# A change to a kernel

A Trainium2 kernel in raw Bass. Each change is traced through the code before it is run; then its result is given, and at the end why.

## The inputs

From the reference program:

~~~python
kernel_name = 'mk_flamingo_gated_d2_seqx_r4_040c79'
~~~

The reference program's inputs, by name, type and shape:

~~~text
x: float32 [2, 1024, 256]
ctx_768: float32 [2, 154, 192]
g_xattn: float32 [2]
g_ffn: float32 [2]
L0_xattn_Wq: float32 [256, 1024]
L0_xattn_Wk: float32 [192, 1024]
L0_xattn_Wv: float32 [192, 1024]
L0_xattn_Wo: float32 [1024, 256]
L0_xattn_bo: float32 [256]
L0_ffn_W1: float32 [8, 256, 1024]
L0_ffn_b1: float32 [8, 1024]
L0_ffn_W2: float32 [8, 512, 256]
L0_ffn_b2: float32 [8, 256]
L0_ffn_Wr: float32 [256, 8]
L0_ffn_br: float32 [8]
L1_xattn_Wq: float32 [256, 1024]
L1_xattn_Wk: float32 [192, 1024]
L1_xattn_Wv: float32 [192, 1024]
L1_xattn_Wout: float32 [1024, 256]
L1_xattn_bout: float32 [256]
L1_ffn_cn_w1: float32 [256, 256]
L1_ffn_cn_b1: float32 [256]
L1_ffn_cn_w2: float32 [256, 128]
L1_ffn_cn_b2: float32 [128]
L1_ffn_cn_w3: float32 [128, 64]
L1_ffn_cn_b3: float32 [64]
L1_ffn_cn_w4: float32 [64, 1]
L1_ffn_cn_b4: float32 [1]
L1_ffn_gc_w1: float32 [256, 128]
L1_ffn_gc_b1: float32 [128]
L1_ffn_gc_w2: float32 [128, 64]
L1_ffn_gc_b2: float32 [64]
L1_ffn_gc_w3: float32 [64, 1]
L1_ffn_gc_b3: float32 [1]
L1_ffn_adaptive_range: float32 [1]
~~~

## The kernel

This version passes the check below. Parts that the changes do not touch are left out, as marked.

~~~python
from contextlib import ExitStack
import numpy as np
import concourse.bass as bass
from concourse import mybir
F32 = mybir.dt.float32
F32R = mybir.dt.float32r
U32 = mybir.dt.uint32
ALU = mybir.AluOpType
ACT = mybir.ActivationFunctionType
AX = mybir.AxisListType
P = 128
EPS = 1e-5
class Attention:
    def __init__(self, index, heads_per_step, keys, remainder_width, scale, bodies):
        self.index = index
# ... lines 16 to 26 left out
def flamingo(nc, t_in, out):
    B, S, D = t_in["x"].shape
    T = B * S
    NT = T // P
    DK = D // P
    _, NKEY, DC = t_in["ctx_768"].shape
    CK = DC // 2
    KEYS = B * NKEY
    INNER = t_in["L0_xattn_Wq"].shape[1]
    NC = INNER // P
    E, _, H2 = t_in["L0_ffn_W1"].shape
    H = H2 // 2
# ... lines 39 to 45 left out
    STEPS = 4 * NT
    TOP = 2
    SLOTS = (TOP * T + E * (P - 1)) // P
    assert SLOTS % 2 == 1
    with ExitStack() as ctx:
        def sb(name, shape, dt=F32):
            return ctx.enter_context(nc.sbuf_tensor(name, shape, dt))
        sems = {}
        def sem(name):
            if name not in sems:
                sems[name] = ctx.enter_context(nc.semaphore(name))
            return sems[name]
        banks = ctx.enter_context(nc.psum_tensor("banks", [P, 8, 512], F32))
        x = sb("x", [P, NT, D])
        ident = sb("ident", [P, P])
        gates = sb("gates", [P, 4])
        stats = sb("stats", [P, NT, 6])
        mean_var = sb("mean_var", [P, NT, 2])
        moments = sb("moments", [P, 4, 2])
        loop_stats = sb("loop_stats", [P, 4, 6])
        zero_eps = sb("zero_eps", [P, 2])
        table = sb("table", [P, 3])
        minus_half = sb("minus_half", [P, NT])
        rstd = sb("rstd", [P, NT])
        xn = sb("xn", [P, D])
        x_biased = sb("x_biased", [P, 2, D])
        xT = sb("xT", [P, 2, DK, P])
# ... lines 73 to 81 stand in the diff
            with ExitStack() as place:
                if offset:
                    place.enter_context(nc.sbuf_tensor("before_" + "_".join(shapes), [P, offset], F32))
# ... lines 85 to 90 stand in the diff
            def __init__(self, name, size):
                self.buffer, self.at = sb(name, [P, size]), 0
            def part(self, n, pattern="p n -> p n", rows=P, dt=F32, **dims):
                view = self.buffer[0:rows, self.at:self.at + n]
                self.at += n
                if dt != F32:
                    view = view.bitcast(dt)
                return view.rearrange(pattern, **dims) if dims else view
        A_SIZE = 2 * NC * 308 + 2 * NC * 3 * P + 6 * 640 + 4 * NC * P
        Wo_high, = split_parts(NC * KW, Wo_high=[P, NC, D])
        K_high, = split_parts(2 * NC * 308 + NC * 3 * P, K_high=[P, NC, KW])
        oT0_high, = split_parts(A_SIZE - 2 * NC * P, oT0_high=[P, 2, NC, P])
        q_high, q_low = split_parts(A_SIZE - 4 * NC * P, q_high=[P, 2, NC, P], q_low=[P, 2, NC, P])
        reg_a = Region("region_a", A_SIZE)
        K0 = reg_a.part(2 * NC * 308, "p (b c n) -> p b c n", b=2, c=NC)
        V = reg_a.part(2 * NC * 3 * P, "p (b c i n) -> p b c i n", b=2, c=NC, i=3)
        probs = reg_a.part(2 * 640, "p (r n) -> p r n", r=2)
        normed = reg_a.part(2 * 640, "p (r n) -> p r n", r=2)
        probsT = reg_a.part(2 * 640, "p (r n) -> p r n", r=2)
        q = reg_a.part(2 * NC * P, "p (r c n) -> p r c n", r=2, c=NC)
        oT = reg_a.part(2 * NC * P, "p (r c n) -> p r c n", r=2, c=NC)
        ctx_rem = oT.rearrange("p r c n -> p (r c n)")[0:CK, 0:4 * P].rearrange("p (k b n) -> p k b n", k=2, b=2)
        ctx_rows = probsT.rearrange("p r n -> p (r n)")[:, 0:3 * DC].rearrange("p (r d) -> p r d", r=3)
        K1 = K0.rearrange("p b c n -> p (b c n)")[:, 0:NC * KW].rearrange("p (c n) -> p c n", c=NC)
        reg_a.at = 0
        b1 = reg_a.part(E * H2, "p (e n) -> p e n", e=E)
        W2 = reg_a.part(E * HK * D, "p (e k n) -> p e k n", e=E, k=HK)
        b2 = reg_a.part(E * D, "p (e n) -> p e n", e=E)
        reg_a.at = 0
        h1T = reg_a.part(NB * 2 * BLK, "p (j m n) -> p j m n", j=NB, m=2)
        h2T = reg_a.part(NB * BLK, "p (j n) -> p j n", j=NB)
        h3T = reg_a.part(NB * BLK, "p (j n) -> p j n", j=NB)
# ... lines 123 to 128 stand in the diff
        reg_b = Region("region_b", 8704)
        Wk = reg_b.part(2 * INNER, "p (k n) -> p k n", rows=CK, k=2)
        Wv = reg_b.part(2 * INNER, "p (k n) -> p k n", rows=CK, k=2)
        Wq = reg_b.part(DK * INNER, "p (k n) -> p k n", k=DK)
        Wo = reg_b.part(NC * D, "p (c n) -> p c n", c=NC)
        reg_b.at = 0
        xn_all = reg_b.part(NT * D, "p (t d) -> p t d", t=NT)
        xg = reg_b.part(2 * D, "p (r d) -> p r d", r=2)
        xgT = reg_b.part(2 * D, "p (r k n) -> p r k n", r=2, k=DK)
        y_slot = reg_b.part(2 * D, "p (r d) -> p r d", r=2)
        a_act = reg_b.part(2 * H, "p (r n) -> p r n", r=2)
        g_act = reg_b.part(2 * H, "p (r n) -> p r n", r=2)
        xeT = reg_b.buffer[:, reg_b.at - 4 * H:reg_b.at - 4 * H + 4 * D].rearrange("p (r k n) -> p r k n", r=4, k=DK)
        actT = reg_b.part(2 * H, "p (r k n) -> p r k n", r=2, k=HK)
        F16 = mybir.dt.float16
        reg_b.at = NT * D
        in_row = reg_b.part(TOP * NT * P // 2, "p (q m) -> p q m", dt=F16, q=TOP * NT)
        numbered = reg_b.part(TOP * NT * SLOTS // 2, "p (q j) -> p q j", dt=F16, q=TOP * NT)
        in_tile = reg_b.part(TOP * NT * SLOTS, "p (q j) -> p q j", q=TOP * NT)
        reg_b.at = 6 * INNER + NC * D
        iota_s = reg_b.part(SLOTS)
        slot_start = reg_b.part(SLOTS)
        iota_row = reg_b.part(P)
        token_id = reg_b.part(NT)
        iota_row16 = reg_b.part(P // 2, dt=F16)
        at = [0]
        def late(n, pattern="p n -> p n", rows=P, **dims):
            view = w1_region[0:rows, at[0]:at[0] + n]
# ... lines 157 to 163 stand in the diff
        cb1, cb2, cb3, cb4 = late(2), late(1), late(1, rows=64), late(1)
        gw1 = late(DK * 128, "p (k n) -> p k n", k=DK)
        gw2, gw3 = late(64), late(1, rows=64)
        gb1, gb2, gb3 = late(1), late(1, rows=64), late(1)
        reach = late(1)
        gw3_wide = late(P, rows=64)
        mean_sb = late(4, "p (k b) -> p k b", k=DK)
        g1, g2, g3 = late(2), late(2, rows=64), late(2)
        half_b4, half_gb3 = late(1), late(1)
        slope = late(2)
        level = late(4, "p (q b) -> p q b", q=2)
        level_part = late(2)
        block_sum = late(DK * NB, "p (k j) -> p k j", k=DK)
        mean_sum = late(4, "p (k b) -> p k b", k=DK)
# ... lines 178 to 184 stand in the diff
        top = sb("top", [P, NT, 8])
        top_at = sb("top_at", [P, NT, 8], U32)
        top_atf = sb("top_atf", [P, NT, TOP])
        chosen = sb("chosen", [P, TOP, NT, E])
        either = sb("either", [P, NT, E])
        totals = sb("totals", [P, NT, E])
        upto = sb("upto", [P, NT, E])
        place = sb("place", [P, NT, E])
        place_i = sb("place_i", [P, NT, E])
        slot_f = sb("slot_f", [P, TOP, NT])
        slot = sb("slot", [P, TOP, NT], U32)
        slot_now = sb("slot_now", [P, 2, TOP], U32)
        weight = sb("weight", [P, 4, NT])
        tiles_cmp = sb("tiles_cmp", [P, E, NT])
        tiles_of = sb("tiles_of", [P, E])
        tiles_end = sb("tiles_end", [P, E])
        tiles_base = sb("tiles_base", [P, E])
        iota_e = sb("iota_e", [P, E])
        iota_t = sb("iota_t", [P, NT])
# ... lines 204 to 210 left out
        xn_rows = nc.dram_tensor("xn_rows", [T, D], F32, kind="Internal").ap()
        y_slots = nc.dram_tensor("y_slots", [SLOTS * P, D], F32, kind="Internal").ap()
# ... lines 213 to 219 left out
        kmean = sb("kmean", [P, NC])
        scores = banks[:, 0:4, :].rearrange("p (r u) n -> p r u n", r=2)
        probsT_ps = banks[:, 4:6, :].rearrange("p u n -> p (u n)")
        o_ps = banks[:, 6, :]
        misc_ps = banks[:, 7, :]
# ... lines 225 to 238 left out
        def kv_units(L):
            units = [("k", c, 0) for c in range(NC)]
# ... lines 241 to 248 left out
        def kv_bank(n):
            return banks[:, n % 4] if n < NC else banks[:, 4 + (n - NC) % 3]
        def pe_kv(pe, L, kinds):
            base = KV0 * L.index
            pe.wait_ge(sem("wk_in"), 16 * (L.index + 1))
            for n, (kind, a, half) in enumerate(kv_units(L)):
                if kind not in kinds:
                    continue
                if n == NC:
                    pe.wait_ge(sem("wv_in"), 16 * (L.index + 1))
                    pe.wait_ge(sem("rem_ready"), 2)
                if n >= (4 if n < NC else NC + 3):
                    pe.wait_ge(sem("kv_sb"), base + n - (3 if n < NC else 2))
# ... lines 262 to 273 left out
        def dve_kv(dve, L, kinds, halves=range(NC)):
            base = KV0 * L.index
            for n, (kind, a, half) in enumerate(kv_units(L)):
# ... lines 277 to 280 left out
                if kind == "k" and L.index == 0:
                    for i in range(2):
                        rows = slice(64 * i, 64 * i + 64)
                        last = dve.tensor_scalar_mul(K0[rows, :, a, i * NKEY:(i + 1) * NKEY],
                                                     bank[rows, 0:KEYS].rearrange("p (b n) -> p b n", b=2), L.scale)
                elif kind == "k":
                    last = dve.tensor_scalar(K1[:, a, 0:KEYS], bank[:, 0:KEYS], L.scale, 0.0, ALU.mult, ALU.add,
                                             accum_out=kmean[:, a:a + 1])
# ... lines 289 to 296 left out
                else:
                    for j in range(L.hs):
                        rows = slice(L.rw * j, L.rw * (j + 1))
# ... lines 300 to 313 left out
        def pe_split(pe, o, left, right, start, stop):
            pe.matmul(o, left[0], right[0], start=start, stop=False)
            pe.matmul(o, left[0], right[1], start=False, stop=False)
            return pe.matmul(o, left[1], right[0], start=False, stop=stop)
        def pe_scores(pe, L, s, g, r, b):
            for u in range(2):
# ... lines 320 to 322 left out
                else:
                    mm = pe_split(pe, o, (q_high[:, r, c, :], q_low[:, r, c, :]), (K_high[:, c, :], K_low[:, c, :]),
                                  True, True)
            mm.then_inc(sem("s_ps"), 1)
        def pe_transpose_x(pe, src):
            for k in range(DK):
                mm = pe.transpose(misc_ps[:, k * P:(k + 1) * P], src[:, k * P:(k + 1) * P], ident[:])
            mm.then_inc(sem("xt_ps"), 1)
        def pe_q(pe, r, half):
            for c in range(4):
                for k in range(DK):
                    mm = pe.matmul(misc_ps[:, c * P:(c + 1) * P], Wq[:, k, (4 * half + c) * P:(4 * half + c + 1) * P],
                                   xT[:, r, k, :], start=(k == 0), stop=(k == DK - 1))
# ... lines 336 to 347 left out
        def pe_out(pe, L, r):
            for c in range(NC):
                mm = pe_split(pe, misc_ps[:, 0:D], [part[:, r, c, :] for part in oT_parts[L.index]],
                              [part[:, c, :] for part in Wo_parts[L.index]], c == 0, c == NC - 1)
            mm.then_inc(sem("y_ps"), 1)
        def pe_attention(pe, L):
            t0, s0 = NT * L.index, STEPS * L.index
# ... lines 355 to 362 left out
            pe.wait_ge(sem("kv_sb"), KV0 * L.index + NC)
# ... lines 364 to 418 left out
            pe.wait_ge(sem("p_norm"), s0 + STEPS)
            pe.wait_ge(sem("pt_sb_act"), s0 + STEPS - 1)
            pe.wait_ge(sem("pt_sb_dve"), s0 + STEPS - 1)
            pe_probsT(pe, L, 3)
            for s in (STEPS - 2, STEPS - 1):
                if L.index == 1:
                    pe_stage(pe, *EARLY[s - (STEPS - 2)], 0)
# ... lines 426 to 429 left out
            pe.wait_ge(sem("o_sb"), s0 + STEPS)
# ... lines 431 to 442 left out
        def pool_rstd(pool, t, n, which, count, slot=None):
            at = slice(t, t + n) if isinstance(t, int) else bass.ds(t, n)
            source = mean_var[:, at] if slot is None else moments[:, slot:slot + 1]
            pool.wait_ge(sem(f"var_{which}"), count)
            pool.tensor_tensor(mean_var[:, at], source, zero_eps[:, :].unsqueeze(1).broadcast_to([P, n, 2]), ALU.add)\
                .then_inc(sem(f"shift_{which}"), 1)
            pool.wait_ge(sem(f"shift_{which}"), count)
            pool.tensor_tensor(rstd[:, at], mean_var[:, at, 1], minus_half[:, 0:n], ALU.pow)\
# ... lines 451 to 458 left out
        def dve_normalize(dve, t):
            dve.tensor_scalar(xn[:], tile_of(x, t), column_of(mean_var[:, :, 0], t), column_of(rstd, t),
                              ALU.subtract, ALU.mult).then_inc(sem("xn_ready"), 1)
        def mix(dve, t, r, c):
# ... lines 463 to 467 left out
            dve.scalar_tensor_tensor(tile_of(x, t), y_pair[:, r, c, :], column_of(w, t), tile_of(x, t),
                                     ALU.mult, ALU.add).then_inc(sem("mixed" if c else "mixed_first"), 1)
        def dve_attention(dve, L):
            t0, s0 = NT * L.index, STEPS * L.index
# ... lines 472 to 481 left out
            def q_rest(t, r, half):
                dve.wait_ge(sem("q_high"), 2 * t + half + 1)
                part = slice(4 * half, 4 * half + 4)
                dve.tensor_tensor(q_low[:, r, part, :], misc_ps.rearrange("p (c n) -> p c n", c=4),
                                  q_high[:, r, part, :].bitcast(F32), ALU.subtract).then_inc(sem("q_sb"), 1)
# ... lines 487 to 495 left out
            if L.index == 1:
                dve.wait_ge(sem("kv_sb"), KV0 + NC)
# ... lines 498 to 502 left out
                dve.tensor_tensor(K_low[:], K1[:], K_high[:].bitcast(F32), ALU.subtract).then_inc(sem("K_split"), 1)
# ... lines 504 to 518 left out
            def row_max(g, s):
                dve.wait_ge(sem("s_ps"), s0 + s + 1)
                if L.index == 0:
                    dve.tensor_reduce(negmax[:, g % 2, :].rearrange("p (u i) -> p u i", u=2),
                                      scores[:, g % 2, :, 0:KEYS].rearrange("p u (i n) -> p u i n", i=2),
                                      AX.X, ALU.max, negate=True).then_inc(sem("bias_ready"), 1)
                    return
                m = scores[:, g % 2, :, KEYS]
                dve.tensor_reduce(negmax[:, g % 2, 0:2], scores[:, g % 2, :, 0:KEYS], AX.X, ALU.max,
                                  negate=True).then_inc(sem("negmax_done"), 1)
                dve.wait_ge(sem("negmax_done"), s + 1)
                dve.tensor_tensor(shifted[:, g % 2, 0:2], negmax[:, g % 2, 0:2], m,
                                  ALU.subtract).then_inc(sem("shifted_done"), 1)
                dve.wait_ge(sem("shifted_done"), s + 1)
                dve.tensor_tensor(bias1[:, g % 2, 0:2], shifted[:, g % 2, 0:2], m, ALU.add).then_inc(sem("bias_ready"), 1)
# ... lines 534 to 540 left out
            def evacuate_o(s, g, r):
                high, low = oT_parts[L.index]
                dve.wait_ge(sem("o_high"), s0 + s + 1)
                part = slice(2 * g, 2 * g + 2)
                dve.tensor_tensor(low[:, r, part, :], o_ps[:, 0:2 * P].rearrange("p (u n) -> p u n", u=2),
                                  high[:, r, part, :].bitcast(F32), ALU.subtract).then_inc(sem("o_sb"), 1)
            def add_y(t, r):
                dve.wait_ge(sem("y_ps"), t0 + t + 1)
                dve.wait_ge(sem("xb_ready"), t0 + t + 1)
                dve.scalar_tensor_tensor(tile_of(x, t), misc_ps[:, 0:D], gates[:, L.index:L.index + 1],
                                         x_biased[:, r, :], ALU.mult, ALU.add).then_inc(sem("y_done"), 1)
            def emit(i, first, last, before, batch, after):
                for r in range(2):
                    t = 2 * i + r
                    t_first, t_last = first and r == 0, last and r == 1
                    for g in range(4):
# ... lines 557 to 572 left out
                        if not (t_first and g < 3):
                            evacuate_o(s - 3, (g - 3) % 4, r if g == 3 else 1 - r)
# ... lines 575 to 583 left out
                            dve.wait_ge(sem("xt_ps"), t0 + t + 2)
                            if L.index == 1:
                                dve.wait_ge(sem("rstd_in"), max(4, t + 3) if isinstance(t, int) else t + 3)
                            dve_normalize(dve, t + 2)
                        if g == 1 and mixing:
                            mix(dve, t + 4, r, 1)
                        if g == 2 and not first:
                            aggregate(dve, t - 2, "out", None, slot=r)
                        if g == 2 and mixing:
                            stats_of(dve, t + 4, "in", slot=2 + r)
                        if g == 3 and not t_first:
                            add_y(t - 1, 1 - r)
                        if L.index == 1 and isinstance(t, int) and t >= NT - 5 and g < 3:
                            early = 3 * (t - (NT - 5)) + g
                            if early <= t - 3:
                                dve.wait_ge(sem("rstd_out"), OUT + early + 1)
                                first_cur(dve, early)
                        if g == 3 and mixing:
                            aggregate(dve, t + 4, "in", None, slot=2 + r)
# ... lines 603 to 610 stand in the diff
                stats_of(dve, t, "out")
            for t in (NT - 2, NT - 1):
                aggregate(dve, t, "out", t0 + t + 1, t == NT - 1)
        def act_attention(act, L):
            t0, s0 = NT * L.index, STEPS * L.index
            def evacuate_xT(t, r):
                act.wait_ge(sem("xt_ps"), t0 + t + 1)
                act.copy(xT[:, r], misc_ps[:, 0:D].rearrange("p (k n) -> p k n", k=DK)).then_inc(sem("xt_sb"), 1)
            def evacuate_probsT(s, parity):
                act.wait_ge(sem("pt_ps"), s0 + s + 1)
                act.copy(probsT[:, parity, 512:640], probsT_ps[:, 512:640]).then_inc(sem("pt_sb_act"), 1)
            def evacuate_q(t, r, half):
                act.wait_ge(sem("q_ps"), 2 * (t0 + t) + half + 1)
                into = q if L.index == 0 else q_high
                act.copy(into[:, r, 4 * half:4 * half + 4, :],
                         misc_ps.rearrange("p (c n) -> p c n", c=4)).then_inc(sem("q_sb" if L.index == 0 else "q_high"), 1)
            def evacuate_o(s, g, r):
                act.wait_ge(sem("o_ps"), s0 + s + 1)
                act.copy(oT_parts[L.index][0][:, r, 2 * g:2 * g + 2, :],
                         o_ps[:, 0:2 * P].rearrange("p (u n) -> p u n", u=2)).then_inc(sem("o_high"), 1)
            def exponentials(g, s):
# ... lines 632 to 634 left out
                for j in range(L.hs):
                    u, i = (j // 2, j % 2) if L.index == 0 else (j, 0)
                    e = act.activation(pr[:, j, 0:L.keys], scores[:, g % 2, u, i * L.keys:(i + 1) * L.keys], ACT.Exp,
                                       bias=bias[:, g % 2, j:j + 1], accum_out=sums[:, g % 2, j:j + 1])
                e.then_inc(sem("p_exp"), 1)
            if L.index == 1:
                act.wait_ge(sem("kmean_done"), 1)
                act.copy(K_high[:], K1[:]).then_inc(sem("K_high"), 1)
                act.wait_ge(sem("wo_in"), 32)
                act.copy(Wo_high[:], Wo[:]).then_inc(sem("Wo_high"), 1)
# ... lines 645 to 649 left out
            if L.index == 0:
                act.wait_ge(sem("kv_ps"), NC)
                act.wait_ge(sem("wo_in"), 16)
                act.copy(Wo0_high[:], Wo[:]).then_inc(sem("Wo_high"), 1)
            def emit(i, first, last, before, batch, after):
                for r in range(2):
                    t = 2 * i + r
                    t_first, t_last = first and r == 0, last and r == 1
                    for g in range(4):
# ... lines 659 to 672 left out
                        if not (t_first and g < 2):
                            evacuate_o(s - 2, (g - 2) % 4, r if g >= 2 else 1 - r)
# ... lines 675 to 677 left out
            evacuate_probsT(STEPS - 1, 1)
            for n in range(2):
                if L.index == 1:
                    act_stage(act, *EARLY[n], 0)
                evacuate_o(STEPS - 2 + n, 2 + n, 1)
# ... lines 683 to 695 left out
        def pool_attention(pool, L):
            t0, s0 = NT * L.index, STEPS * L.index
            def emit(i, first, last, before, batch, after):
                for r in range(2):
                    t = 2 * i + r
                    for g in range(4):
# ... lines 702 to 716 left out
                        if L.index == 0 and first and r == 0 and g < 2:
                            pool.wait_ge(sem("Wo_high"), 1)
                            pool.wait_ge(sem("kv_ps"), KV0)
                            part = slice(g * NC // 2, (g + 1) * NC // 2)
                            pool.tensor_tensor(Wo0_low[:, part], Wo[:, part], Wo0_high[:, part].bitcast(F32),
                                               ALU.subtract).then_inc(sem("Wo_split"), 1)
# ... lines 723 to 730 left out
                        if g == 2:
                            pool.wait_ge(sem("xn_ready"), t0 + t + 1)
                            if not first:
                                pool.wait_ge(sem("y_done"), t0 + t - 1)
                            pool.tensor_tensor(x_biased[:, r, :], tile_of(x, t), gated_bo[:],
                                               ALU.add).then_inc(sem("xb_ready"), 1)
            if L.index == 0:
                pool.wait_ge(sem("eps_ready"), 1)
                pool_rstd(pool, 0, 4, "in", 1)
                pool.wait_ge(sem("gates_ready"), 1)
                pool.wait_ge(sem("bo_in"), 16)
                pool.tensor_tensor(gated_bo[:], gated_bo[:], gates[:, 0:1].broadcast_to([P, D]), ALU.mult)\
                    .then_inc(sem("gbo_ready"), 1)
                pool_rstd(pool, 4, NT - 4, "in", 2)
                pool.wait_ge(sem("gbo_ready"), 1)
            else:
                pool.wait_ge(sem("bo_in"), 32)
                pool.tensor_tensor(gated_bo[:], gated_bo[:], gates[:, 1:2].broadcast_to([P, D]), ALU.mult)\
                    .then_inc(sem("gbo_ready"), 1)
                pool_rstd(pool, 2, 2, "in", 4)
                pool.wait_ge(sem("Wo_high"), 2)
# ... lines 752 to 757 stand in the diff
            pe.wait_ge(sem("y_done"), NT)
            for n in range(NT + 3):
                if n < NT:
                    pe.wait_ge(sem("xe_ready"), n + 1)
                    if n >= 4:
                        pe.wait_ge(sem("xet_sb"), n - 3)
                    for k in range(DK):
                        mm = pe.transpose(banks[:, n % 4, k * P:(k + 1) * P], xn_all[:, n, k * P:(k + 1) * P], ident[:])
                    mm.then_inc(sem("xet_ps"), 1)
                if n >= 3:
                    t = n - 3
                    pe.wait_ge(sem("xet_sb"), t + 1)
                    for k in range(DK):
                        mm = pe.matmul(banks[:, 4 + t // 4, t * E:(t + 1) * E], xeT[:, t % 4, k, :], Wr[:, k, :],
                                       start=(k == 0), stop=(k == DK - 1), skip_group_check=True)
                    mm.then_inc(sem("logit_ps"), 1)
            pe.wait_ge(sem("either_ready"), NT // 4)
            pe.matmul(banks[:, 4, 0:NT * E], before[:], either.rearrange("p t e -> p (t e)"), start=True, stop=True)
            pe.matmul(banks[:, 5, 0:NT * E], ones[:], either.rearrange("p t e -> p (t e)"), start=True, stop=True)\
                .then_inc(sem("rank_ps"), 1)
            for n in range(TOP * NT):
# ... lines 779 to 781 left out
                mm = pe.matmul(banks[:, 6, 0:SLOTS], in_row[:, n, :], numbered[:, n, :], start=(n == 0),
                               stop=(n == TOP * NT - 1))
            mm.then_inc(sem("token_ps"), 1)
        def pool_routing(pool):
            pool.wait_ge(sem("in_tile_ready"), 1)
            for c in range(TOP):
                n = slice(c * NT, (c + 1) * NT)
                pool.tensor_tensor(numbered[:, n], in_tile[:, n], token_id.unsqueeze(2).broadcast_to([P, NT, SLOTS]),
                                   ALU.mult).then_inc(sem("numbered_ready"), 1)
        def dve_routing(dve):
# ... lines 792 to 798 left out
            for t in range(NT):
                dve.tensor_scalar(xn_all[:, t, :], x[:, t, :], mean_var[:, t, 0:1], rstd[:, t:t + 1],
                                  ALU.subtract, ALU.mult).then_inc(sem("xe_ready"), 1)
            for t0 in range(0, NT, 4):
                at = slice(t0, t0 + 4)
                dve.wait_ge(sem("logit_ps"), t0 + 4)
                link(dve.tensor_tensor(logits[:, at], banks[:, 4 + t0 // 4, t0 * E:(t0 + 4) * E].rearrange("p (t e) -> p t e", t=4),
                                       br[:, :].unsqueeze(1).broadcast_to([P, 4, E]), ALU.add))
# ... lines 807 to 812 left out
                link(dve.tensor_copy(top_atf[:, at], top_at[:, at, 0:TOP]))
                for c in range(TOP):
                    last = dve.tensor_tensor(chosen[:, c, at], iota_e[:].unsqueeze(1).broadcast_to([P, 4, E]),
                                             top_atf[:, at, c].unsqueeze(2).broadcast_to([P, 4, E]), ALU.is_equal)
                link(last)
                dve.tensor_tensor(either[:, at], chosen[:, 0, at], chosen[:, 1, at], ALU.add)\
                    .then_inc(sem("either_ready"), 1)
            dve.tensor_tensor(weight[:, 0, :], top[:, :, 1], top[:, :, 0], ALU.subtract).then_inc(sem("margin_ready"), 1)
            dve.wait_ge(sem("rank_ps"), 1)
            link(dve.tensor_copy(totals[:], banks[:, 5, 0:NT * E].rearrange("p (t e) -> p t e", t=NT)))
            for e in range(E):
                last = dve.tensor_tensor_scan(upto[:, :, e], ones[:, 0:NT], totals[:, :, e], 0.0, ALU.mult, ALU.add)
# ... lines 825 to 827 left out
            link(dve.tensor_reduce(tiles_of[:], tiles_cmp[:], AX.X, ALU.add))
            link(dve.tensor_tensor_scan(tiles_end[:], ones[:, 0:E], tiles_of[:], 0.0, ALU.mult, ALU.add))
            link(dve.tensor_tensor(owner_cmp, iota_s[0:1, :].unsqueeze(2).broadcast_to([1, SLOTS, E]),
                                   tiles_end[0:1, :].unsqueeze(1).broadcast_to([1, SLOTS, E]), ALU.is_ge))
            link(dve.tensor_reduce(owner_f[:], owner_cmp, AX.X, ALU.add))
            dve.tensor_scalar(owner[:], owner_f[:], float(E - 1), None, ALU.min).then_inc(sem("owner_ready"), 1)
            link(dve.tensor_tensor(tiles_base[:], tiles_end[:], tiles_of[:], ALU.subtract))
            link(dve.tensor_tensor(place_i[:], upto[:], totals[:], ALU.subtract))
            link(dve.tensor_tensor(place[:], place_i[:], banks[:, 4, 0:NT * E].rearrange("p (t e) -> p t e", t=NT), ALU.add))
            link(dve.scalar_tensor_tensor(place_i[:], tiles_base[:].unsqueeze(1).broadcast_to([P, NT, E]), float(P),
                                          place[:], ALU.mult, ALU.add))
            for c in range(TOP):
                link(dve.tensor_tensor(place[:], chosen[:, c], place_i[:], ALU.mult))
                link(dve.tensor_reduce(slot_f[:, c, :], place[:], AX.X, ALU.add))
# ... lines 842 to 845 left out
            link(dve.tensor_tensor(slot_part[:, 1], slot_f[:], slot_part[:, 0], ALU.subtract))
# ... lines 847 to 855 left out
            dve.tensor_copy(token_of[:], banks[:, 6, 0:SLOTS]).then_inc(sem("token_ready"), 1)
# ... lines 857 to 861 left out
        def act_routing(act):
            for t in range(NT):
# ... lines 864 to 866 left out
                act.copy(xeT[:, t % 4], banks[:, t % 4, 0:D].rearrange("p (k n) -> p k n", k=DK)).then_inc(sem("xet_sb"), 1)
# ... lines 868 to 894 left out
        def pe_experts(pe):
# ... lines 896 to 898 left out
            def turn_x(j, i, r):
                pe.wait_ge(sem(f"xg_in{r}"), 16 * (i + 1))
                for k in range(DK):
                    mm = pe.transpose(misc_ps[:, k * P:(k + 1) * P], xg[:, r, k * P:(k + 1) * P], ident[:])
                mm.then_inc(sem("xgt_ps"), 1)
            def hidden(e, r, part):
                for k in range(DK):
                    w = W1[:, bass.ds(e, 1), k, part * H:(part + 1) * H].rearrange("p a n -> p (a n)")
                    mm = pe.matmul(banks[:, 2 * r + part, :], xgT[:, r, k, :], w, start=(k == 0), stop=(k == DK - 1))
# ... lines 908 to 915 left out
            def emit(i):
                first = isinstance(i, int) and i == 0
                for j, r in body_tiles(i):
# ... lines 919 to 928 left out
                    for k in range(HK):
                        mm = pe.transpose(banks[:, 4 + r, k * P:(k + 1) * P], a_act[:, r, k * P:(k + 1) * P], ident[:])
# ... lines 931 to 941 left out
                    for k in range(HK):
                        w = W2[:, bass.ds(e, 1), k, :].rearrange("p a n -> p (a n)")
                        mm = pe.matmul(o_ps[:, 0:D], actT[:, r, k, :], w, start=(k == 0), stop=(k == HK - 1))
                    mm.then_inc(sem("ey_ps"), 1)
            slot_bodies(pe, emit)
        def act_experts(act):
            def evacuate_x(j, r):
                act.wait_ge(sem("xgt_ps"), j + 1)
                act.copy(xgT[:, r], misc_ps[:, 0:D].rearrange("p (k n) -> p k n", k=DK)).then_inc(sem("xgt_sb"), 1)
# ... lines 951 to 956 left out
            def emit(i):
                first = isinstance(i, int) and i == 0
                for j, r in body_tiles(i):
# ... lines 960 to 962 left out
                    act.copy(actT[:, r], banks[:, 4 + r, :].rearrange("p (k n) -> p k n", k=HK)).then_inc(sem("at_sb"), 1)
# ... lines 964 to 969 left out
        def dve_experts(dve):
            dve.wait_ge(sem("owner_ready"), 1)
            dve.wait_ge(sem("b12_in"), 32)
            def inputs(j, r, wait_free):
                e = owner_of(dve, j)
                for part, buf, ps, read in ((0, a_act, "ha_ps", "a_read"), (1, g_act, "hg_ps", "g_read")):
# ... lines 976 to 981 left out
                    dve.tensor_tensor(buf[:, r, :], banks[:, 2 * r + part, :],
                                      b1[:, bass.ds(e, 1), part * H:(part + 1) * H].rearrange("p a n -> p (a n)"),
                                      ALU.add).then_inc(sem(read), 1)
            inputs(0, 0, False)
            def emit(i):
                first = isinstance(i, int) and i == 0
                for j, r in body_tiles(i):
# ... lines 989 to 994 left out
                    dve.tensor_tensor(y_slot[:, r], o_ps[:, 0:D], b2[:, bass.ds(e, 1), :].rearrange("p a n -> p (a n)"),
                                      ALU.add).then_inc(sem("ey_sb"), 1)
# ... lines 997 to 1028 left out
        def load_coupling(eng):
            n = "L1_ffn_"
            def ld(dst, src):
                eng.dma_start(dst, src).then_inc(sem("coupling_in"), 16)
            ld(cw1, t_in[n + "cn_w1"].rearrange("(k p) n -> p k n", p=P))
# ... lines 1034 to 1045 left out
        LOADS = 16
# ... lines 1047 to 1052 left out
        def cycles(eng, emit):
            emit(0)
            with eng.Fori(1, CYCLES - 1) as c:
                emit(c)
            emit(CYCLES - 1)
        def is_first(c):
            return isinstance(c, int) and c == 0
        def is_last(c):
            return isinstance(c, int) and c == CYCLES - 1
        def pe_stage(pe, kind, j, c):
            if kind == "turn":
                if is_first(c):
                    pe.wait_ge(sem("cur_first"), 4 * j + 4)
                else:
                    pe.wait_ge(sem("cur_ready"), NB * (c - 1) + j + 1)
                for k in range(DK):
                    for t in range(4):
                        mm = pe.transpose(banks[:, 2 * j + k, t * P:(t + 1) * P],
                                          cur[:, 4 * j + t, k * P:(k + 1) * P], ident[:])
                mm.then_inc(sem("turn_ps"), 1)
            elif kind == "l1":
# ... lines 1074 to 1081 stand in the diff
                for k in range(2):
                    mm = pe.matmul(banks[:, 2 * j, :], cw2[:, k, :], h1T[:, j, k, :], start=(k == 0), stop=(k == 1))
                mm.then_inc(sem("l2_ps"), 1)
            elif kind == "l3":
                pe.wait_ge(sem("l2_sb"), NB * c + j + 1)
                pe.matmul(banks[0:64, 2 * j + 1, :], cw3, h2T[:, j, :], start=True, stop=True).then_inc(sem("l3_ps"), 1)
            else:
                pe.wait_ge(sem("l3_sb"), NB * c + j + 1)
                for t in range(4):
                    mm = pe.matmul(banks[:, 2 * j, t:t + 1], h3T[0:64, j, t * P:(t + 1) * P], cw4, start=True, stop=True)
                mm.then_inc(sem("l4_ps"), 1)
        def pe_coupling(pe):
            def global_layer(n):
                o = banks[:, 2 * NB - 1, 2 * n:2 * n + 2]
                if n == 0:
                    pe.wait_ge(sem("mean_sb"), 1)
                    for k in range(DK):
                        mm = pe.matmul(o, gw1[:, k, :], mean_sb[:, k, :], start=(k == 0), stop=(k == DK - 1))
                elif n == 1:
                    pe.wait_ge(sem("g_sb"), 1)
                    mm = pe.matmul(o[0:64], gw2, g1, start=True, stop=True)
                else:
                    pe.wait_ge(sem("g_sb"), 2)
                    pe.wait_ge(sem("gw3_wide_ready"), 1)
# ... lines 1106 to 1111 stand in the diff
                        global_layer(AFTER.index((kind, j)))
                    if is_first(c) and (kind, j) == ("l1", NB - 1):
                        pe.wait_ge(sem("g_sb"), 3)
                    pe_stage(pe, kind, j, c)
            cycles(pe, emit)
        AFTER = [("l1", 2), ("l2", 1), ("l3", 0)]
# ... lines 1118 to 1130 stand in the diff
                    a = act.activation(h1T[:, j, m, :], banks[:, 2 * j + m, :], ACT.Gelu, bias=cb1[:, m:m + 1])
                a.then_inc(sem("l1_sb"), 1)
            elif kind == "l2":
                act.wait_ge(sem("l2_ps"), NB * c + j + 1)
                act.activation(h2T[:, j, :], banks[:, 2 * j, :], ACT.Gelu, bias=cb2).then_inc(sem("l2_sb"), 1)
            elif kind == "l3":
                act.wait_ge(sem("l3_ps"), NB * c + j + 1)
                act.activation(h3T[0:64, j, :], banks[0:64, 2 * j + 1, :], ACT.Gelu, bias=cb3).then_inc(sem("l3_sb"), 1)
            else:
                act.wait_ge(sem("l4_ps"), NB * c + j + 1)
                act.activation(tf[:, 4 * j:4 * j + 4], banks[:, 2 * j, 0:4], ACT.Tanh, bias=half_b4,
                               scale=0.5).then_inc(sem("tf_ready"), 1)
        def act_coupling(act):
            act.wait_ge(sem("coupling_in"), 16 * LOADS)
            act.wait_ge(sem("halves_ready"), 1)
            def global_layer(n):
                dst, rows, bias = ((g1, P, gb1), (g2, 64, gb2), (g3, P, half_gb3))[n]
                src = banks[0:rows, 2 * NB - 1, 2 * n:2 * n + 2]
                act.wait_ge(sem("g_ps"), n + 1)
                if n < 2:
                    act.activation(dst, src, ACT.Gelu, bias=bias).then_inc(sem("g_sb"), 1)
                else:
                    act.activation(dst, src, ACT.Tanh, bias=bias, scale=0.5).then_inc(sem("g_sb"), 1)
            def emit(c):
                for kind, j in (FIRST_ORDER if is_first(c) else ORDER):
                    if is_first(c) and (kind, j) in AFTER:
                        global_layer(AFTER.index((kind, j)))
                    act_stage(act, kind, j, c)
            cycles(act, emit)
# ... lines 1160 to 1165 stand in the diff
                first_cur(dve, t)
            dve.wait_ge(sem("coupling_in"), 16 * LOADS)
            dve.tensor_scalar_mul(half_b4, cb4, 0.5)
            dve.tensor_scalar_mul(half_gb3, gb3, 0.5).then_inc(sem("halves_ready"), 1)
# ... lines 1170 to 1175 stand in the diff
            dve.wait_ge(sem("level_step"), 1)
            dve.tensor_scalar_mul(mean_sb, mean_sum, 1.0 / S).then_inc(sem("mean_sb"), 1)
            dve.wait_ge(sem("g_sb"), 3)
            dve.tensor_scalar(level_part, g3, reach, 0.7, ALU.mult, ALU.mult).then_inc(sem("level_step"), 1)
            dve.wait_ge(sem("level_step"), 2)
            dve.tensor_scalar(level[:, 0, :], level_part, 1.0, 0.1, ALU.mult, ALU.add)
            dve.tensor_scalar(level[:, 1, :], level_part, -1.0, -0.1, ALU.mult, ALU.add).then_inc(sem("level_step"), 1)
            dve.wait_ge(sem("level_step"), 3)
            def coefficients(j, c):
                b = j // (NB // B)
                tiles = slice(4 * j, 4 * j + 4)
                dve.wait_ge(sem("tf_ready"), NB * c + j + 1)
                t2 = tf[:, tiles].unsqueeze(2).broadcast_to([P, 4, 2])
                dve.tensor_scalar(coef[:, tiles, 0:4:3], t2, slope[:, 0:1], level[:, 0, b:b + 1], ALU.mult, ALU.add)
                dve.tensor_scalar(coef[:, tiles, 1:3], t2, slope[:, 1:2], level[:, 1, b:b + 1], ALU.mult, ALU.add)\
                    .then_inc(sem("coef_ready"), 1)
            def twisted(j):
                return twist[:, 4 * j:4 * j + 4, :]
            def update(j, c):
                tiles = slice(4 * j, 4 * j + 4)
                dve.wait_ge(sem("twist_ready"), NB * c + j + 1)
                dve.tensor_tensor(cur[:, tiles, :], cur[:, tiles, :], twisted(j), ALU.add)\
                    .then_inc(sem("cur_ready"), 1)
            def gain(j, source, name):
                tiles = slice(4 * j, 4 * j + 4)
                dve.scalar_tensor_tensor(x[:, tiles, :], source, gates[:, 3:4], x[:, tiles, :],
                                         ALU.mult, ALU.add).then_inc(sem(name), 1)
            def last_twist(j):
                dve.wait_ge(sem("coef_ready"), NB * (CYCLES - 1) + j + 1)
                twist_half(dve, j, 1).then_inc(sem("half_twisted"), 1)
                dve.wait_ge(sem("half_twisted"), j + 1)
                dve.wait_ge(sem("twist_ready"), NB * (CYCLES - 1) + j + 1)
                dve.wait_ge(sem("x_partial"), j + 1)
# ... lines 1209 to 1214 stand in the diff
                    for j in range(NB):
# ... lines 1216 to 1228 stand in the diff
            src = slice(128, 256) if h == 0 else slice(0, 128)
            return eng.tensor_tensor(
                twist[:, tiles, h * 128:(h + 1) * 128].rearrange("p t (s n) -> p t s n", s=2),
                cur[:, tiles, src].rearrange("p t (s n) -> p t s n", s=2),
                coef[:, tiles, 2 * h:2 * h + 2].unsqueeze(3).broadcast_to([P, 4, 2, 64]), ALU.mult)
        def pool_coupling(pool):
            def emit(c):
                for j in range(NB):
                    pool.wait_ge(sem("coef_ready"), NB * c + j + 1)
                    half = twist_half(pool, j, 0)
                    if not is_last(c):
                        half = twist_half(pool, j, 1)
                    half.then_inc(sem("twist_ready"), 1)
            cycles(pool, emit)
        @block.sync
        def _(sp):
            xs = t_in["x"].rearrange("b s d -> (b s) d").rearrange("(t p) d -> p t d", p=P)
            c2 = t_in["ctx_768"].rearrange("b s d -> (b s) d")
# ... lines 1247 to 1271 left out
            for j in range(NB):
                sp.wait_ge(sem("x_final"), j + 1)
                sp.dma_start(outs[:, 4 * j:4 * j + 4], x[:, 4 * j:4 * j + 4]).then_inc(sem("stored"), 16)
            sp.wait_ge(sem("stored"), 16 * NB)
# ... lines 1276 to 1327 left out
        def _(dve):
            dve.wait_ge(sem("ctxT_ps"), 1)
            dve.tensor_copy(ctxT[:, :, :], banks[0:CK, 0:2, 0:KEYS]).then_inc(sem("ctxT_ready"), 1)
# ... lines 1331 to 1348 left out
        def _(pe):
            pe.wait_ge(sem("ctx_in"), 32)
            pe.wait_ge(sem("ident_ready"), 1)
            for k in range(2):
                for r in range(3):
                    n = P if r < 2 else KEYS - 256
                    mm = pe.transpose(banks[0:CK, k, r * P:r * P + n], ctx_rows[0:n, r, k * CK:(k + 1) * CK],
# ... lines 1356 to 1382 left out
~~~

## The check

Each version is built for the chip and then run in the instruction-level simulator with its race detector on. The run must end, and the outputs must be finite and agree with the reference within bounds. A version can fail by a data race, a semaphore race, a deadlock, NaN or inf, wrong values, a read of memory that it has not written, or a refusal by the build. The simulator fills memory that was never written with NaN and refuses most reads of bytes that still belong to an earlier tile. The race detector takes semaphore waits and drains, with what follows from them, as order. Queue order serves between TensorE's matmuls and transposes, except in the row-tile case below; on another engine it does not order a compute instruction's write after an earlier compute instruction's read, whatever the distance. It also counts as data races, when nothing orders them, two engines on one PSUM bank and 32-partition quadrant, reads included; two matmuls from different row tiles of one tiling mode into one bank and quadrant; and two Pool instructions in which different Q7 cores both read or both write the same 16 partitions, the cores being counted from each operand's start partition. A wait on an engine's compute instruction covers its earlier compute instructions. Most reads of SBUF or PSUM bytes last written under another tensor's name are refused, padding included.

## Change 1, to the kernel above

~~~diff
--- before.py
+++ after.py
@@ -73,9 +73,6 @@
         gated_bo = sb("gated_bo", [P, D])
         ctxT = sb("ctxT", [CK, 2, KEYS])
         ctx_rem1 = sb("ctx_rem1", [CK, 2, P])
-        BLK = 4 * P
-        NB = T // BLK
-        CYCLES = 3
         ones = sb("ones", [P, P])
         before = sb("before", [P, P])
         def split_parts(offset, **shapes):
@@ -85,6 +82,12 @@
                 return [place.enter_context(nc.sbuf_tensor(n, shape, F32R)) for n, shape in shapes.items()]
         KW = KEYS + 2
         K_low, Wo_low = split_parts(E * DK * H2 - NC * (KW + D), K_low=[P, NC, KW], Wo_low=[P, NC, D])
+        BLK = 4 * P
+        NB = T // BLK
+        CYCLES = 3
+        curT_high, = split_parts(NT * D, curT_high=[P, NB, DK, BLK])
+        cw1_high, cw1_low = split_parts(E * DK * H2 - NC * (KW + D) - 2 * DK * 256, cw1_high=[P, DK, 256],
+                                        cw1_low=[P, DK, 256])
         w1_region = sb("W1", [P, E * DK * H2])
         W1 = w1_region[:].rearrange("p (e k n) -> p e k n", e=E, k=DK)
         class Region:
@@ -123,6 +126,7 @@
         twist = reg_a.part(4 * D * NB, "p (t d) -> p t d", d=D)
         Wo0_high, Wo0_low = split_parts(0, Wo0_high=[P, NC, D], Wo0_low=[P, NC, D])
         oT_high, oT_low = split_parts(0, oT_high=[P, 2, NC, P], oT_low=[P, 2, NC, P])
+        curT_low, = split_parts(NC * 2 * 2 * P, curT_low=[P, NB, DK, BLK])
         oT0_low, = split_parts(6 * INNER, oT0_low=[P, 2, NC, P])
         oT_parts = ((oT0_high, oT0_low), (oT_high, oT_low))
         Wo_parts = ((Wo0_high, Wo0_low), (Wo_high, Wo_low))
@@ -157,7 +161,7 @@
             at[0] += n
             return view.rearrange(pattern, **dims) if dims else view
         cur = late(NT * D, "p (t d) -> p t d", t=NT)
-        curT = late(NB * DK * BLK, "p (j k n) -> p j k n", j=NB, k=DK)
+        late(NB * DK * BLK)
         cw1 = late(DK * 256, "p (k n) -> p k n", k=DK)
         cw2 = late(2 * 128, "p (k n) -> p k n", k=2)
         cw3, cw4 = late(64), late(1, rows=64)
@@ -178,7 +182,7 @@
         tf = late(NT)
         y_pair = late(4 * D, "p (r i d) -> p r i d", r=2, i=2)
         coef = late(NT * 4, "p (t q) -> p t q", t=NT)
-        assert at[0] <= E * DK * H2 - NC * (KW + D)
+        assert at[0] <= E * DK * H2 - NC * (KW + D) - 2 * DK * 256
         Wr = sb("Wr", [P, DK, E])
         br = sb("br", [P, E])
         logits = sb("logits", [P, NT, E])
@@ -603,8 +607,10 @@
             bodies(dve, L, emit)
             evacuate_o(STEPS - 3, 1, 1)
             evacuate_probsT(STEPS - 1, 1)
-            evacuate_o(STEPS - 2, 2, 1)
-            evacuate_o(STEPS - 1, 3, 1)
+            for n in range(2):
+                if L.index == 1:
+                    turned_rest(dve, n, 0)
+                evacuate_o(STEPS - 2 + n, 2 + n, 1)
             add_y(NT - 1, 1)
             for t in (NT - 2, NT - 1):
                 dve.wait_ge(sem("y_done"), t0 + t + 1)
@@ -752,6 +758,11 @@
                 pool.tensor_tensor(Wo_low[:], Wo[:], Wo_high[:].bitcast(F32), ALU.subtract).then_inc(sem("Wo_split"), 1)
                 pool.wait_ge(sem("gbo_ready"), 2)
             bodies(pool, L, emit)
+            if L.index == 1:
+                pool.wait_ge(sem("coupling_in"), 16 * LOADS)
+                pool.tensor_copy(cw1_high[:], cw1).then_inc(sem("cw1_high"), 1)
+                pool.wait_ge(sem("cw1_high"), 1)
+                pool.tensor_tensor(cw1_low[:], cw1, cw1_high[:].bitcast(F32), ALU.subtract).then_inc(sem("cw1_split"), 1)
             pool_rstd(pool, NT - 2, 2, "out", OUT * (L.index + 1))
         def pe_routing(pe):
             pe.wait_ge(sem("wr_in"), 32)
@@ -1074,8 +1085,9 @@
                 pe.wait_ge(sem("turn_sb"), NB * c + j + 1)
                 for m in range(2):
                     for k in range(DK):
-                        mm = pe.matmul(banks[:, 2 * j + m, :], cw1[:, k, m * P:(m + 1) * P], curT[:, j, k, :],
-                                       start=(k == 0), stop=(k == DK - 1))
+                        cols = slice(m * P, (m + 1) * P)
+                        mm = pe_split(pe, banks[:, 2 * j + m, :], (cw1_high[:, k, cols], cw1_low[:, k, cols]),
+                                      (curT_high[:, j, k, :], curT_low[:, j, k, :]), k == 0, k == DK - 1)
                 mm.then_inc(sem("l1_ps"), 1)
             elif kind == "l2":
                 pe.wait_ge(sem("l1_sb"), NB * c + j + 1)
@@ -1106,6 +1118,7 @@
                     mm = pe.matmul(o, gw3_wide, g2, start=True, stop=True)
                 mm.then_inc(sem("g_ps"), 1)
             pe.wait_ge(sem("coupling_in"), 16 * LOADS)
+            pe.wait_ge(sem("cw1_split"), 1)
             def emit(c):
                 for kind, j in (FIRST_ORDER if is_first(c) else ORDER):
                     if is_first(c) and (kind, j) in AFTER:
@@ -1118,13 +1131,7 @@
         def act_stage(act, kind, j, c):
             if kind == "turn":
                 act.wait_ge(sem("turn_ps"), NB * c + j + 1)
-                if is_first(c):
-                    for k in range(DK):
-                        a = act.activation(curT[:, j, k, :], banks[:, 2 * j + k, :], ACT.Copy,
-                                           accum_out=block_sum[:, k, j:j + 1])
-                else:
-                    a = act.copy(curT[:, j], banks[:, 2 * j:2 * j + 2, :])
-                a.then_inc(sem("turn_sb"), 1)
+                act.copy(curT_high[:, j], banks[:, 2 * j:2 * j + 2, :]).then_inc(sem("turn_high"), 1)
             elif kind == "l1":
                 act.wait_ge(sem("l1_ps"), NB * c + j + 1)
                 for m in range(2):
@@ -1160,6 +1167,13 @@
         def first_cur(dve, t):
             dve.tensor_scalar(tile_of(cur, t), tile_of(x, t), column_of(mean_var[:, :, 0], t), column_of(rstd, t),
                               ALU.subtract, ALU.mult).then_inc(sem("cur_first"), 1)
+        def turned_rest(dve, j, c):
+            turned = banks[:, 2 * j:2 * j + 2, :]
+            dve.wait_ge(sem("turn_high"), NB * c + j + 1)
+            if is_first(c):
+                dve.tensor_reduce(block_sum[:, :, j], turned, AX.X, ALU.add)
+            dve.tensor_tensor(curT_low[:, j], turned, curT_high[:, j].bitcast(F32), ALU.subtract)\
+                .then_inc(sem("turn_sb"), 1)
         def dve_coupling(dve):
             dve.wait_ge(sem("rstd_out"), 2 * OUT)
             for t in (NT - 3, NT - 2, NT - 1):
@@ -1170,6 +1184,8 @@
             dve.tensor_scalar_mul(slope[:, 0:1], reach, 0.3)
             dve.tensor_scalar_mul(slope[:, 1:2], reach, -0.3)
             dve.tensor_copy(gw3_wide, gw3.broadcast_to([64, P])).then_inc(sem("gw3_wide_ready"), 1)
+            turned_rest(dve, 2, 0)
+            turned_rest(dve, 3, 0)
             dve.wait_ge(sem("turn_sb"), NB)
             sums_of = block_sum.rearrange("p k (b j) -> p k b j", b=B)
             dve.tensor_reduce(mean_sum, sums_of, AX.X, ALU.add).then_inc(sem("level_step"), 1)
@@ -1209,6 +1225,8 @@
                 gain(j, twisted(j), "x_final")
             def emit(c):
                 if is_last(c):
+                    turned_rest(dve, 2, c)
+                    turned_rest(dve, 3, c)
                     for j in range(NB):
                         dve.wait_ge(sem("cur_ready"), NB * (c - 1) + j + 1)
                         gain(j, cur[:, 4 * j:4 * j + 4, :], "x_partial")
@@ -1216,13 +1234,19 @@
                         coefficients(j, c)
                         last_twist(j)
                     return
+                if not is_first(c):
+                    turned_rest(dve, 2, c)
+                    turned_rest(dve, 3, c)
                 coefficients(0, c)
                 coefficients(1, c)
                 update(0, c)
                 coefficients(2, c)
                 coefficients(3, c)
-                for j in range(1, NB):
-                    update(j, c)
+                update(1, c)
+                turned_rest(dve, 0, c + 1)
+                update(2, c)
+                turned_rest(dve, 1, c + 1)
+                update(3, c)
             cycles(dve, emit)
         def twist_half(eng, j, h):
             tiles = slice(4 * j, 4 * j + 4)
~~~

### Trace

1. Hunks in order.
   - The constants BLK, NB and CYCLES move down. New F32R tensors curT_high and cw1_high/low lie over w1_region.
   - curT_low lies over region_b. The late curT becomes an unnamed gap, and the late assert loses 2*DK*256 words.
   - DVE's attention tail gains turned_rest(n, 0). Pool's attention tail splits cw1, with semaphores cw1_high and cw1_split.
   - PE l1 becomes pe_split, and PE waits on cw1_split.
   - The ACT turn becomes one copy that increments turn_high.
   - turned_rest on DVE makes block_sum and curT_low and increments turn_sb. DVE calls it in setup and in the cycles.

2. Sizes. DK=2, NC=8 (pe_q has two halves of four), KEYS=308, D=256 and NB=4, so T=2048 and NT=16. With H=512 and HK=4, b1+W2+b2 take E*2304 words against A_SIZE 19008, so E=8 fits and makes SLOTS 39, which is odd. w1_region is then 16384 words.

3. Does w1_region still hold its tenants?
   - `late` sums as follows: cur 4096, gap 4096, cw1 512, cw2 256, cw3+cw4 65, cb 5, gw1 256, gw2/gw3/gb 68, reach 1, gw3_wide 128, the small ones from mean_sb to tf 48, y_pair 1024, coef 64. The total is 10619.
   - The limit is 16384 - 8*(310+256) - 1024 = 10832, so the assert holds.
   - curT_high starts at 4096 with 4*2*512 = 4096 words, exactly the gap.
   - cw1_high covers 10832..11344 and cw1_low 11344..11856; K_low begins at 11856. None overlap.

4. curT_low is created after region_a, so it lies over region_b, at words 4096..8192.
   - In layer 1, Wq is 4096..6144, Wo is 6144..8192, and oT_high/oT_low are 0..4096.
   - The first write is turned_rest(0,0), while oT is still live; the two are disjoint. It covers 4096..5120, part of Wq.
   - Could PE still read Wq? DVE waits turn_high, ACT had waited turn_ps, and that transpose follows PE's last pe_q. A wait covers PE's earlier instructions.
   - Blocks 2 and 3 lie over Wo. Its layer-1 readers are the ACT copy to Wo_high and the Pool subtract to Wo_low. Later increments of both engines (o_high, xb_ready) are waited on by DVE. iota_s starts at 8192 and is untouched.

5. Names. curT_high is written only by ACT, and is read by DVE (bitcast) and PE under the same name. curT_low is written by DVE and read by PE. cw1_high is written by pool.tensor_copy and cw1 stays in W1 from the DMA. No read crosses names, and each PE read follows turn_sb or `pe.wait_ge(sem("cw1_split"), 1)`.

6. Pool pair: the copy increments cw1_high, Pool waits for 1, then subtracts. That also covers the core-order warning for consecutive Pool instructions. Operands are SBUF only, and every one starts at partition 0.
   Does the coupling_in wait block anything? The lines that issue the loads are left out. Pool's later work is only the rstd of the last two tiles and coupling, and no printed line ties the loads to those.

7. PSUM for turn j, banks 2j and 2j+1.
   - PE transposes, ACT copies and increments turn_high, and DVE waits NB*c+j+1 and only then reads. ACT and DVE never share the bank at once, which matters because the Trainium skill's PSUM page counts even two reads as a collision.
   - l1 j overwrites both banks after turn_sb, now incremented by DVE's last read, so both readers are done.
   - Bank 7 is also used by global_layer: layer 0 waits mean_sb, issued after DVE waits turn_sb 4. The order holds.

8. block_sum: tensor_reduce takes [P,2,512] to [P,2] without an increment; the following tensor_tensor increments turn_sb. The wait for NB=4 on DVE covers the reduces before mean_sum reads them. The same-engine read after write has its wait.

9. Counts. For c=0, blocks 0 and 1 are turned in the attention tail and 2 and 3 in setup. emit(0) skips 2,3 and does 0,1 for cycle 1. The loop trip c=1 does 2,3 of cycle 1 and 0,1 of cycle 2; emit(2) does 2,3 of cycle 2. turn_sb reaches 12, always in the order j=0..3. is_first(c+1) is false, so no reduce is emitted.

10. Attention tail, for deadlock.
   - PE issues turn 0, which needs cur_first 4; turn 1 needs 8. By tile 15 DVE has issued first_cur up to 12, before its tail.
   - ACT copies turn 0, then evacuates o(STEPS-2). DVE takes turned_rest 0, then its own o part. If PE waits o_sb before the last o, DVE has already passed turned_rest 0. Turn 1 is issued before that last o, so turned_rest 1 waits on nothing later.
   - EARLY's definition is left out. With `*EARLY[n]` replaced by turned_rest(n) on DVE, entries turn 0 and turn 1 fit banks 0..3.

11. Cycles, for deadlock.
   - turned_rest(0,c+1) comes after update(0,c) and update(1,c), so cur_ready for turn 0 is met. PE and ACT must finish their cycle-c stages first; those need turn_sb 4(c+1), already given by turned_rest(3,c), and otherwise each other or what DVE issued before, such as cur_ready and, in the first cycle, mean_sb.
   - turned_rest(1,c+1) follows update 2, so turn 1 is released, and turn 2 as well should ORDER place it earlier. turned_rest(2) and (3) follow update 3. l4 waits on nothing from DVE's coefficients. ORDER is left out, but any order with ascending turns and turn before l1 passes.
   - In setup, halves_ready and gw3_wide_ready are issued before turned_rest(2,0), so ACT coupling starts.

12. Reuse over cycles. ACT rewrites curT_high[j] after turn_ps of c+1. PE's l1 j of c lies before that and had waited turn_sb, so both PE's and DVE's reads are covered. DVE rewrites curT_low through the same chain. The write-after-read suspicion ends there.

13. Arithmetic. l1 accumulates six products per m: start on the first of k=0, stop on the last of k=1. All operands are F32R, N=512 and one bank. The low·low term is dropped, as for K and Wo. ACT and DVE reading PSUM is legal, and their outputs are in SBUF.

14. Weighing. No fault was found. The riskiest new access is DVE's write of curT_low over Wq and Wo, closed by `dve.wait_ge(sem("turn_high"), NB * c + j + 1)` behind turn_ps. The remaining doubt is in the unseen ORDER, EARLY and coupling-load lines. The forecast is a pass.

Verdict before the run: it passes the check (chance of passing: 86 in 100).

### Result

The version passed the check.

## Why change 1 passed

A near version failed with a data race:

~~~text
PsumBankConflict: PSUM bank conflict (core 0): Activation READ(banks) and the earlier DVE READ(banks) both use PSUM bank 0, partitions 0-31, and nothing orders them: the earlier instruction is DVE instruction #1245 and engine Activation is only synchronized with DVE instructions through #1241.
Prior Instruction I-4959 : DVE TensorReduce wait:S[turn_ps]>=1 out=[dt.float32@W1_set+9503:[[16384, 128], [4, 2]]] in=[dt.float32@banks_set:[[4096, 128], [512, 2], [1, 512]]] op=AluOpType.add axis=AxisListType.X 
[cut]
~~~

From that version to this one:

~~~diff
--- before.py
+++ after.py
@@ -1170,8 +1170,7 @@
         def turned_rest(dve, j, c):
             turned = banks[:, 2 * j:2 * j + 2, :]
+            dve.wait_ge(sem("turn_high"), NB * c + j + 1)
             if is_first(c):
-                dve.wait_ge(sem("turn_ps"), j + 1)
                 dve.tensor_reduce(block_sum[:, :, j], turned, AX.X, ALU.add)
-            dve.wait_ge(sem("turn_high"), NB * c + j + 1)
             dve.tensor_tensor(curT_low[:, j], turned, curT_high[:, j].bitcast(F32), ALU.subtract)\
                 .then_inc(sem("turn_sb"), 1)
@@ -1180,5 +1179,4 @@
             for t in (NT - 3, NT - 2, NT - 1):
                 first_cur(dve, t)
-            turned_rest(dve, 2, 0)
             dve.wait_ge(sem("coupling_in"), 16 * LOADS)
             dve.tensor_scalar_mul(half_b4, cb4, 0.5)
@@ -1187,4 +1185,5 @@
             dve.tensor_scalar_mul(slope[:, 1:2], reach, -0.3)
             dve.tensor_copy(gw3_wide, gw3.broadcast_to([64, P])).then_inc(sem("gw3_wide_ready"), 1)
+            turned_rest(dve, 2, 0)
             turned_rest(dve, 3, 0)
             dve.wait_ge(sem("turn_sb"), NB)
~~~

The place most likely to break is PSUM banks `2 * j` and `2 * j + 1`, which ACT's copy into `curT_high` and DVE's `turned_rest` both read. In this version `dve.wait_ge(sem("turn_high"), NB * c + j + 1)` stands before both DVE reads, the `tensor_reduce` into `block_sum` and the subtract into `curT_low`. ACT raises `turn_high` on the copy itself, so its read is over before DVE starts.

In the near version the reduce waited only for `turn_ps`, the count that also releases ACT's copy, and the `turn_high` wait came after it. The message names `DVE TensorReduce wait:S[turn_ps]>=1` against an Activation read of bank 0, likely `act.copy(curT_high[:, j], ...)` with j=0. ACT was synchronized with DVE only through #1241, not #1245. Moving the wait above the reduce orders the pair.

The deciding rule comes from the message and from the Trainium skill's PSUM page: two engines on one bank and quadrant collide even when both only read. The page reports error status and wrong data for such reads on trn2; neither version was run on a chip.

On the way out, DVE's last read increments `turn_sb`, and PE waits for it before `l1` overwrites the banks.

The trace in hindsight. Step 7 decided it: it put both DVE reads behind `turn_high` and recalled that two reads collide. Step 8 added that `turn_sb` covers the reduces before `mean_sum`.

Step 11 is false where it says "any order with ascending turns and turn before l1 passes". In the first cycle `global_layer(0)` runs before `("l1", 2)` and waits `mean_sb`, which needs `turn_sb` 4. So turn 3 must precede `l1` 2.

The layout sum holds: `block_sum` falls at word 9503, as the message prints.

Steps 4, 6, 10 and 11 rested on left-out lines: the last `pe_q`, the coupling loads, `EARLY` and the orders. The pass settles these for the simulator.

To carry over. When an evacuation of one PSUM bank and quadrant is split between ACT and DVE, check that every read by the second engine, an added reduce included, stands after a wait on the first engine's own completion and not merely on the TensorE count that releases both.
